# A change to a kernel

A Trainium2 kernel in raw Bass. Each change is traced through the code before it is run; then its result is given, and at the end why.

## The inputs

The reference program's inputs, by name, type and shape:

~~~text
L0_attn_input_states: float32 [2, 512, 512]
L0_attn_in_proj_w: float32 [18560, 512]
L0_attn_conv_w: float32 [10240, 1, 4]
L0_attn_conv_b: float32 [10240]
L0_attn_dt_bias: float32 [128]
L0_attn_A_log: float32 [128]
L0_attn_D: float32 [128]
L0_attn_norm_w: float32 [8192]
L0_attn_out_w: float32 [512, 8192]
L0_ffn_w1: float32 [1376, 512]
L0_ffn_w3: float32 [1376, 512]
L0_ffn_w2: float32 [512, 1376]
L0_ffn_lora_A1: float32 [16, 512]
L0_ffn_lora_B1: float32 [1376, 16]
L0_ffn_lora_A3: float32 [16, 512]
L0_ffn_lora_B3: float32 [1376, 16]
L0_ffn_lora_A2: float32 [16, 1376]
L0_ffn_lora_B2: float32 [512, 16]
~~~

## The kernel

This version passes the check below. Parts that the changes do not touch are left out, as marked.

~~~python
from contextlib import ExitStack
import concourse.bass as bass
from concourse import mybir
F32 = mybir.dt.float32
F32R = mybir.dt.float32r
ALU = mybir.AluOpType
ACT = mybir.ActivationFunctionType
P = 128
BATCH, SEQ, HID = 2, 512, 512
TOK = BATCH * SEQ
KT = HID // P
HEADS, HDIM, GROUPS = 128, 64, 8
# ... lines 13 to 16 left out
CHUNKS = TOK // P
SC = SEQ // P
# ... lines 19 to 25 left out
EPS = 1e-5
FAR = 1.0e38
QUARTERS = 4
QH = GH // QUARTERS
PIECE = KT * P
SQ = 32
QUADS = P // SQ
# ... lines 33 to 77 left out
ACT_ABS, ACT_EXP, ACT_SIG, ACT_LN = (2, 9), (3, 10), (4, 11), (5, 12)
ACT_ECUM = (6, 13)
ACT_CDEC = (8, 15)
def some(n):
    return not isinstance(n, int) or n > 0
def up_part(i):
    return i // UP_TILES, i % UP_TILES // 2, i % 2
def rows_of(m):
    return P if m < FT - 1 else FLAST
def build(nc, x_in, wp_in, ow_in, wdt_in, par_in, dt_bias_in, a_log_in,
          w1_in, w3_in, w2_in, la_in, lb_in, l2_in, out):
    rows_dram = nc.dram_tensor("cum_scratch", (CHUNKS, HEADS, P), F32, kind="Internal").ap()
# ... lines 90 to 95 stand in the diff
            return ctx.enter_context(nc.sbuf_tensor(name, shape, dt))
        def sem(name):
            return ctx.enter_context(nc.semaphore(name))
        x_h, x_l = sb("x_h", [P, KT, TOK], F32R), sb("x_l", [P, KT, TOK], F32R)
        acc = sb("acc", [P, CHUNKS, HID])
        ident, ones = sb("ident", [P, P]), sb("ones", [P, 1])
        ident_r = sb("ident_r", [P, P], F32R)
        minus_half, eps = sb("minus_half", [P, 1]), sb("eps", [P, 1])
        cdecT = sb("cdecT", [P, CHUNKS])
        stats = sb("stats", [P, CHUNKS, 6])
        moments = sb("moments", [P, CHUNKS, 2])
# ... lines 107 to 113 stand in the diff
        def under(name, shape):
            with nc.sbuf_tensor(name, shape, F32) as t:
                return t
        sgT = under("sgT", [P, BATCH, CT, SEQ])
        sgT_r = sc("sgT_r", [P, BATCH, CT, SEQ], F32R)
        x_ch = under("x_ch", [P, BATCH, CT, SEQ])
        x_chr = sc("x_chr", [P, BATCH, CT, SEQ], F32R)
        ow_h = sc("ow_h", [P, CT, HID], F32R)
        ow_raw = under("ow_raw", [P, CT, HID])
        ow_l = sc("ow_l", [P, CT, HID], F32R)
        w_h = sc("w_h", [P, WRING, PIECE], F32R)
# ... lines 125 to 129 left out
        ec_sq = under("ec_sq", [P, QUADS, CT, SQ])
# ... lines 131 to 139 left out
        gT_sq = under("gT_sq", [P, QUADS, CT, SQ])
# ... lines 141 to 192 left out
        expz = fix = late[:, TOK:2 * TOK]
        onep = dA = late[:, 2 * TOK:3 * TOK]
        sigz = late[:, 3 * TOK:4 * TOK]
        rows = x_ch[:, 1, :, :].rearrange("p k t -> p (k t)")
        dtT, elastT, ecumT, ncumT = [rows[:, k * TOK:(k + 1) * TOK] for k in range(4)]
        colsT = [t[:, h * 512:(h + 1) * 512] for t in (xw, state) for h in range(2)]
        wdt_raw = xdt[:, 0:PIECE]
        wdt_h, wdt_l = ow_h[:, CT - 1, :], ow_l[:, CT - 1, :]
        bank = [ctx.enter_context(nc.psum_tensor(f"bank{i}", [P, 512], F32)) for i in range(8)]
        xt_r = [b.bitcast(F32R) for b in bank[2:4]]
        pj, xt, yb, cbb, ob = bank[0:2], bank[2:4], bank[4:6], bank[6], bank[7]
# ... lines 204 to 211 stand in the diff
            return gates[:, c // SC, c % 2 * KT:c % 2 * KT + KT, 0:P]
        def norm_bank(k, c):
            if k == 0:
                return (xt + yb)[c % 4]
            return pj[0] if c == SC - 1 else xt[c % 2 if c < SC else 1]
        x_loaded = [sem(f"x_loaded{i}") for i in range(CHUNKS)]
        small_loaded = sem("small_loaded")
        wdt_loaded = sem("wdt_loaded")
        w_loaded = [sem(f"w_loaded{i}") for i in range(WRING)]
        ow_loaded = [sem(f"ow_loaded{j}") for j in range(CT)]
        unit_loaded = [sem(f"unit_loaded{b}") for b in range(BATCH)]
# ... lines 223 to 243 left out
        x_l_ready = sem("x_l_ready")
# ... lines 245 to 256 left out
        tap0_ready = sem("tap0_ready")
        tap_step = sem("tap_step")
        conv_ready = sem("conv_ready")
        silu_done = sem("silu_done")
        gate_done = sem("gate_done")
        early_gates = sem("early_gates")
        tx_done = sem("tx_done")
        x_turned = sem("x_turned")
        x_stored = [sem(f"x_stored{n}") for n in range(2)]
        x_fetched = sem("x_fetched")
        mt_done = sem("mt_done")
# ... lines 268 to 274 stand in the diff
        s_ready = sem("s_ready")
        xdt_ready = sem("xdt_ready")
        xw_ready = sem("xw_ready")
        xw_h_ready = sem("xw_h_ready")
        xw_l_ready = sem("xw_l_ready")
        z_done = sem("z_done")
        z_scaled = sem("z_scaled")
        b_tok_ready = sem("b_tok_ready")
        b_low_ready = sem("b_low_ready")
        y_ready = sem("y_ready")
        g_half = sem("g_half")
# ... lines 286 to 288 left out
        sum_ready = sem("sum_ready")
        gTh_ready = sem("gTh_ready")
        gTl_ready = sem("gTl_ready")
        mean_ready = sem("mean_ready")
# ... lines 293 to 334 left out
        cols_bank = xt + [ob]
# ... lines 336 to 362 left out
        def stored_no(K):
            return 16 * QUADS * ((K + 1) // 2)
        @block.sync
        def _(sp):
# ... lines 367 to 373 left out
            def load_ow(g, js):
                if some(g):
# ... lines 376 to 384 left out
            def load_decay(g, k, q):
                src = rows_dram[k].rearrange("(n h) t -> n (h t)", h=QH)[g * QUARTERS + q]
                sp.dma_start(decay[:, quarter(q), :].rearrange("p h t -> p (h t)"),
                             src.unsqueeze(0).broadcast_to([P, QH * P])).then_inc(decay_loaded[q], 16)
            def load_ec(g, k):
                for a in range(2):
                    src = ecum_dram[k, a].rearrange("(g n) t -> g (n t)", g=GROUPS)[g]
                    sp.dma_start(ec[a * HDIM:(a + 1) * HDIM, :, :].rearrange("p n t -> p (n t)"),
                                 src.unsqueeze(0).broadcast_to([HDIM, CT * P])).then_inc(ec_loaded, 16)
            def store_x(g, k):
                K = g * CHUNKS + k
                sp.wait_ge(x_turned, K)
                dst = xt_dram[K % 2].rearrange("(b t) (c f) -> c t b f", b=QUADS, c=QUADS)
                for q in range(QUADS):
                    sp.dma_start(dst[q], x_sq_of(k)[q * SQ:(q + 1) * SQ, :, :, :].rearrange("p b n t -> p b (n t)")
                                 ).then_inc(x_stored[K % 2], 16)
            def fetch_x(g, k):
                K = g * CHUNKS + k
# ... lines 403 to 408 stand in the diff
                             ncumT[:, seq(b)].rearrange("p (c t) -> p c t", c=SC)).then_inc(rows_stored, 16)
            def store_ecum(b):
                for a in range(2):
                    dst = ecum_dram.rearrange("c a m t -> a m c t")[a, :, b * SC:(b + 1) * SC, :]
                    src = ecumT[a:P:2, seq(b)].rearrange("p (c t) -> p c t", c=SC)
                    sp.dma_start(dst, src).then_inc(ecum_stored, 16)
            x_t = x_in.rearrange("(c p) n -> c p n", p=P)
            for c in range(CHUNKS):
                sp.dma_start(acc[:, c, :], x_t[c]).then_inc(x_loaded[c], 16)
                if c == SC - 1:
                    sp.dma_start(wdt_raw, wdt_in).then_inc(wdt_loaded, 16)
# ... lines 420 to 484 left out
            KEND = GROUPS * CHUNKS
            def load_up(i):
                _, m, w = up_part(i)
                n = KT * rows_of(m)
                sp.wait_ge(pj_done, up_no(i - WRING + 1))
                sp.dma_start(w_raw[:, i % WRING, 0:n], (w1_in, w3_in)[w][:, m * PIECE:m * PIECE + n]
                             ).then_inc(w_loaded[i % WRING], 16)
            def load_w2(m):
                sp.dma_start(w2_full[m], w2_in[0:rows_of(m), m, :]).then_inc(w2_loaded[m], 16)
            def first_up():
                sp.wait_ge(g_ready, LAST * CHUNKS + SC)
                sp.dma_start(lora[:, 0:LA_COLS], la_in).then_inc(lora_loaded, 16)
                sp.dma_start(lb_raw, lb_in).then_inc(lora_loaded, 16)
                for i in range(WRING - 1):
# ... lines 499 to 508 stand in the diff
                    if k == SC:
# ... lines 510 to 515 stand in the diff
                    load_up(WRING - 1)
                for p in LAST_PAIRS[k]:
                    if k == CHUNKS - 1 and p == LAST_PAIRS[k][-1]:
                        sp.wait_ge(g_ready, KEND)
                        sp.dma_start(b2_raw, l2_in[:, 0:HID]).then_inc(lora2_loaded, 16)
                        sp.dma_start(a2_raw, l2_in[:, HID:HID + FFN]).then_inc(lora2_loaded, 16)
                    load_up(2 * p + WRING)
# ... lines 523 to 528 stand in the diff
                for k in range(CHUNKS):
                    b, c = k // SC, k % SC
# ... lines 531 to 536 stand in the diff
                    if c == 0:
                        gu, bu = following(g, b)
                        if some(K):
                            sp.wait_ge(g_ready, K)
                        load_par(gu, bu)
                        load_unit(gu, bu)
                    if k == 0:
                        if some(g):
                            load_next_w(g - 1, False, 1, TILES - 1)
                            load_ow(g, range(OW_EARLY, OW_EARLY + 2))
                        else:
                            refill(TILES - 1)
                            load_next_w(g, last, b, tiles[0])
                            load_next_w(g, last, b, tiles[1])
                    if more:
# ... lines 552 to 557 stand in the diff
                        store_x(gn, kn)
                    else:
                        fetch_x(gn, kn)
                    if c == 0:
                        sp.wait_ge(x_stored[1], stored_no(K + 1))
                    if more and kn % SC > 0:
                        if some(n_across(gn, kn)):
                            sp.wait_ge(z_scaled, n_across(gn, kn))
                        load_ec(gn, kn)
                    if c == 0 and k > 0:
                        load_next_w(g, last, b - 1, TILES - 1)
                    elif c > 0 and tiles:
                        load_next_w(g, last, b, tiles[0] - 1)
                    first = not some(K)
# ... lines 572 to 577 stand in the diff
                        store_x(gn, kn + 1)
                    if k == 0 and not first:
                        load_ow(g, range(OW_EARLY + 2, CT))
                    for i in tiles[2 if first else 1:-1]:
                        load_next_w(g, last, b, i)
                    if k == CHUNKS - 1:
# ... lines 584 to 589 stand in the diff
            body(GROUPS - 1, True)
            sp.wait_ge(out_done, 2 * KEND)
            for m in range(W2RING + 1, FT):
                load_w2(m)
            sp.wait_ge(lora2_l_ready, 2)
            load_w2(W2RING)
            for i in range(2 * LAST_PAIRS[CHUNKS - 1][-1] + 2 + WRING, 2 * UP_TILES):
                load_up(i)
            out_t = out.rearrange("(c p) n -> c p n", p=P)
            for c in range(CHUNKS):
                sp.wait_ge(result_ready, c + 1)
                sp.dma_start(out_t[c], acc[:, c, :]).then_inc(out_stored, 16)
            sp.wait_ge(out_stored, 16 * CHUNKS)
        @block.gpsimd
        def _(pool):
            pool.memset(ident[:, :], 0.0).then_inc(pool_step, 1)
            pool.memset(ones[:, :], 1.0).then_inc(pool_step, 1)
            pool.memset(minus_half[:, :], -0.5).then_inc(pool_step, 1)
            pool.memset(eps[:, :], EPS).then_inc(pool_step, 1)
# ... lines 609 to 612 left out
            def norm_inverse(k, c):
                n = k * CHUNKS + c
                pool.wait_ge(moments_ready, n + 1)
                pool.tensor_tensor(inv_std[:, c:c + 1], moments[:, c, 1:2], eps[:, :], ALU.add).then_inc(var_ready, 1)
# ... lines 617 to 656 left out
            def square_sum(g, k):
                K = g * CHUNKS + k
                pool.wait_ge(sq_ready, K + 1)
                pool.tensor_tensor(y[:, 0:4, :], y[:, 0:4, :], y[:, 4:8, :], ALU.add).then_inc(sum_step, 1)
                pool.wait_ge(sum_step, 2 * K + 1)
                pool.tensor_tensor(y[:, 0:2, :], y[:, 0:2, :], y[:, 2:4, :], ALU.add).then_inc(sum_step, 1)
                pool.wait_ge(sum_step, 2 * K + 2)
                pool.tensor_tensor(y[:, 0, :], y[:, 0, :], y[:, 1, :], ALU.add).then_inc(sum_ready, 1)
            def inverse_root(g, k):
                K = g * CHUNKS + k
                pool.wait_ge(mean_ready, K + 1)
                pool.tensor_tensor(rstd[:, :], mean_sq[:, :], minus_half[:, :], ALU.pow).then_inc(rstd_ready, 1)
# ... lines 669 to 730 left out
            def body(g, last):
                for k in range(CHUNKS):
# ... lines 733 to 759 left out
                    if some(g * CHUNKS + k):
# ... lines 761 to 794 left out
        def _(act):
# ... lines 796 to 850 left out
            def copy_b(g, k):
                K = g * CHUNKS + k
                act.wait_ge(mt_done, K + 1)
                act.activation(b_tok_h[:, :], cbb[:, P:2 * P], ACT.Copy).then_inc(b_tok_ready, 1)
            def xw_high(g, k):
                if k % SC == SC - 1:
                    return
                act.wait_ge(xw_ready, n_state(g, k) + 1)
                act.activation(xw_h[:, :], xw[:, :], ACT.Copy).then_inc(xw_h_ready, 1)
            def gT_high(g, k):
                K, b, c = g * CHUNKS + k, k // SC, k % SC
                act.wait_ge(g_ready, K + 1)
                if some(K):
                    act.wait_ge(out_done, 2 * K)
                act.activation(gT_h[:, :, :], sgT[:, b, :, tok(c)], ACT.Copy).then_inc(gTh_ready, 1)
            def square(g, k):
# ... lines 867 to 873 stand in the diff
            for c in range(SC):
                norm_high(0, c)
                if c == 1:
                    act.wait_ge(wdt_loaded, 16)
                    act.activation(wdt_h, wdt_raw, ACT.Copy).then_inc(wdt_h_ready, 1)
            w_high(0, 0, 0)
            def absolute(b):
                act.wait_ge(dt_psum, b + 1)
                act.activation(absz[:, seq(b)], dt_bank[b][:, :], ACT.Abs, bias=dt_bias[:, :]).then_inc(act_head, 1)
            def decayed(b):
                act.wait_ge(dve_head, head_last(b))
# ... lines 885 to 956 left out
            KEND = GROUPS * CHUNKS
# ... lines 958 to 1040 left out
            def body(g, last):
                for k in range(CHUNKS):
# ... lines 1043 to 1085 left out
                    first = not some(g * CHUNKS + k)
                    if first:
# ... lines 1088 to 1093 left out
                    if first:
                        tile(tiles[2:3])
                    copy_b(gn, kn)
                    if k == 0:
                        if not first:
                            ow_high(g, OW_EARLY)
                        ow_high(g, OW_EARLY + 1)
                    if not first:
                        tile(tiles[1:2])
                    exps(gn, kn, 0)
                    if k == 0:
                        if not first:
# ... lines 1106 to 1114 left out
                    if not first:
                        tile(tiles[3:-1])
                    exps(gn, kn, 3)
                    if first:
                        tile(tiles[3:-1])
                    silus()
                    tile(tiles[-1:])
            body(0, False)
            for g in range(1, GROUPS - 1):
                body(g, False)
            body(GROUPS - 1, True)
            up_silu(10)
            norm_high(1, CHUNKS - 1)
            up_high(24)
# ... lines 1129 to 1135 stand in the diff
                up_silu(FT + m)
                for i in range(UP_TILES + 2 * m + LEAD, UP_TILES + 2 * m + LEAD + 2):
                    if i < 2 * UP_TILES:
                        up_high(i)
                if m < W2RING:
                    w2_high(m)
                if 0 < m <= FHID:
                    hid_high(m - 1)
            for m in range(FT):
                if m >= W2RING:
                    w2_high(m)
# ... lines 1147 to 1149 left out
        def _(dve):
# ... lines 1151 to 1169 left out
            def norm_low(k, c):
                dve.wait_ge(x_h_ready, k * CHUNKS + c + 1)
                dve.tensor_tensor(x_l[:, :, tok(c)], norm_bank(k, c)[:, :].rearrange("p (k t) -> p k t", k=KT),
                                  x_h[:, :, tok(c)].bitcast(F32), ALU.subtract).then_inc(x_l_ready, 1)
# ... lines 1174 to 1180 left out
            def step_log(b):
                v = seq(b)
                dve.wait_ge(act_head, ACT_EXP[b])
                step(dve.tensor_scalar(dtT[:, v], dt_bank[b][:, :], dt_bias[:, :], 0.0, ALU.add, ALU.max))
                n = step(dve.tensor_scalar(onep[:, v], expz[:, v], 1.0, None, ALU.add))
                assert n == head_u(b)
                after(n)
                step(dve.scalar_tensor_tensor(out=fix[:, v], in0=onep[:, v], scalar=-1.0, in1=expz[:, v],
                                              op0=ALU.add, op1=ALU.subtract))
            def step_size(b):
# ... lines 1191 to 1195 left out
                n = step(dve.tensor_tensor(dtT[:, v], dtT[:, v], fix[:, v], ALU.add))
                assert n == head_dt(b)
            def step_sums(b):
# ... lines 1199 to 1201 left out
                for c in range(b * SC, (b + 1) * SC):
                    n = step(dve.tensor_tensor_scan(ncumT[:, tok(c)], ones[:, :].broadcast_to([P, P]), dA[:, tok(c)],
                                                    0.0, ALU.mult, ALU.add))
# ... lines 1205 to 1235 left out
            def taps(gu, bu, i):
                u = 2 * gu + bu
                t = tile_at(u, i)[1]
                for s in range(1, TAPS):
# ... lines 1240 to 1244 left out
                    dve.scalar_tensor_tensor(out=conv(bu, t)[:, s:], in0=bank_of(u, i)[:, 0:SEQ - s], scalar=w,
                                             in1=conv(bu, t)[:, s:], op0=ALU.mult, op1=ALU.add
# ... lines 1247 to 1251 left out
            def scale_x(g, k):
# ... lines 1253 to 1255 left out
                if some(K):
# ... lines 1257 to 1263 left out
                if not some(K):
                    for h in range(2):
                        last = dve.tensor_tensor(per_head(xdt[:, half(h)]), per_head(xt[h][:, :]),
# ... lines 1267 to 1269 left out
                xs = xw.rearrange("p (a s n t) -> p a n s t", a=2, s=QUADS // 2, n=CT)
                xd = xdt.rearrange("p (n a s t) -> p a n s t", n=CT, a=2, s=QUADS // 2)
                dts = cols[:, b, DT, c, :].rearrange("p (n a) -> p a n", a=2)
                for a in range(2):
                    by = dts[:, a, :].unsqueeze(2).unsqueeze(3).broadcast_to([P, CT, QUADS // 2, SQ])
                    last = dve.tensor_tensor(xd[:, a, :, :, :], xs[:, a, :, :, :], by, ALU.mult)
                last.then_inc(xdt_ready, 1)
            def turn_x(g, k, K0):
# ... lines 1278 to 1280 left out
                if c == 1:
                    if some(K - 1):
                        dve.wait_ge(z_scaled, n_across(g, k))
                elif some(K0):
                    dve.wait_ge(out_done, 2 * K0)
                dve.transpose(x_sq_of(k).rearrange("p b n t -> p n b t"), x_ch[:, b, :, tok(c)]).then_inc(x_turned, 1)
            def scores(g, k, q):
                K = g * CHUNKS + k
                if q == 0:
                    dve.wait_ge(b_tok_ready, K + 1)
                    dve.tensor_tensor(b_tok_l[:, :], cbb[:, P:2 * P], b_tok_h[:, :].bitcast(F32), ALU.subtract).then_inc(b_low_ready, 1)
                dve.wait_ge(exp_ready, K * QUARTERS + q + 1)
                d = decay[:, quarter(q), :]
                dve.tensor_tensor(d, d, cbb[:, 0:P].unsqueeze(1).broadcast_to([P, QH, P]), ALU.mult).then_inc(s_ready, 1)
# ... lines 1295 to 1304 left out
            def add_skip(g, k):
                K, b, c = g * CHUNKS + k, k // SC, k % SC
                for n in range(CT):
# ... lines 1308 to 1310 left out
                    last = dve.scalar_tensor_tensor(out=ys, in0=x_ch[:, b, n, tok(c)], scalar=par[:, b, D0 + n:D0 + n + 1],
                                                    in1=ys, op0=ALU.mult, op1=ALU.add)
                last.then_inc(y_ready, 1)
            def gated(g, k):
                K, b, c = g * CHUNKS + k, k // SC, k % SC
                if c == 0:
                    dve.wait_ge(gate_done, gate_no(2 * g + b, CT))
                    if K == 0:
                        dve.wait_ge(early_gates, EARLY_GATES // 2)
                dve.wait_ge(y_ready, K + 1)
                for h in range(2):
                    s = sgT[:, b, h * 4:h * 4 + 4, tok(c)]
                    dve.tensor_tensor(s, yb[h][:, :].rearrange("p (n t) -> p n t", n=4), s, ALU.mult
                                      ).then_inc(g_ready if h else g_half, 1)
# ... lines 1325 to 1332 left out
            def add_state(g, k):
# ... lines 1334 to 1336 left out
                dve.wait_ge(st_done, n_state(g, k) + 1)
                if c > 0:
                    dve.wait_ge(state_faded, n_fade(g, k) + 1)
                if isinstance(g, int) and g == 0 and k == 0:
                    dve.wait_ge(cols_stored[2], 16)
                    dve.wait_ge(cols_stored[3], 16)
                for h in range(2):
                    if c > 0:
                        last = dve.tensor_tensor(state[:, half(h)], state[:, half(h)], xt[h][:, :], ALU.add)
                    else:
                        last = dve.tensor_copy(state[:, half(h)], xt[h][:, :])
# ... lines 1348 to 1355 stand in the diff
                dve.wait_ge(rstd_ready, K + 1)
                dve.scalar_tensor_tensor(out=acc[:, k, :], in0=ob[:, :], scalar=rstd[:, 0:1], in1=acc[:, k, :],
                                         op0=ALU.mult, op1=ALU.add).then_inc(acc_ready, 1)
            def copy_cols(b):
                for k in range(KINDS):
                    m = b * KINDS + k
                    dve.wait_ge(cols_psum, m + 1)
                    if m >= 4:
                        dve.wait_ge(cols_stored[m % 4], 16)
                    src = cols_bank[k][:, :].rearrange("p (c g h) -> p g c h", c=SC, g=GROUPS)
                    dst = colsT[m % 4].rearrange("p (g c h) -> p g c h", g=GROUPS, c=SC)
                    dve.tensor_copy(dst, src).then_inc(cols_out, 1)
# ... lines 1368 to 1410 left out
            def merge(m):
# ... lines 1412 to 1414 left out
                dve.tensor_tensor(w2_full[m], w2_full[m], (cbb, ob)[m % 2][0:r, :], ALU.add).then_inc(merged, 1)
# ... lines 1416 to 1422 left out
            def last_chunk(k):
                pairs = LAST_PAIRS[k]
                if k == SC:
                    turn_x(LAST, k + 2, LAST * CHUNKS + k)
                    add_skip(LAST, k)
                    add_state(LAST, k)
                    norm_apply(1, k - 1)
                    gated(LAST, k)
                    norm_low(1, k - 1)
                    scale_x(LAST, k + 1)
                    scale_across(LAST, k + 1)
                    lb_low()
                    low_low(0)
                    for q in range(QUARTERS):
# ... lines 1437 to 1448 stand in the diff
                if k < CHUNKS - 1:
                    scale_x(LAST, k + 1)
                norm_moments(1, k - 1)
                if k < CHUNKS - 1:
# ... lines 1453 to 1458 stand in the diff
                    gate_up(pairs[1])
                    norm_low(1, k - 1)
                else:
                    gate_up(pairs[1])
                    norm_low(1, k - 1)
                    lora2_low()
                    mean_square(LAST, k)
                    accumulate(LAST, k)
                    norm_moments(1, k)
                    norm_apply(1, k)
                    gate_up(pairs[1] + 1)
                    norm_low(1, k)
            def body(g, last):
                for k in range(CHUNKS):
# ... lines 1473 to 1475 left out
                    more, gn, kn = next_chunk(last, g, k)
                    def taps_of(ii):
                        for i in ii:
                            if TILE_ORDER[i][0] == "c":
                                taps(gu, bu, i)
                    if last and b == 1:
                        last_chunk(k)
                        continue
                    late = last and c == SC - 1
                    before = (g, k - 1) if k else (g - 1, CHUNKS - 1)
                    first = not some(g * CHUNKS + k)
# ... lines 1487 to 1492 stand in the diff
                        turn_x(g, k + 2, g * CHUNKS + k)
                    if c == SC - 1:
                        turn_x(gn, kn, g * CHUNKS + k)
                    add_skip(g, k)
                    if first:
                        gated(g, k)
                        add_state(g, k)
# ... lines 1500 to 1507 stand in the diff
                        turn_x(gn, kn + 1, g * CHUNKS + k)
                    if late:
                        norm_low(1, 0)
                        norm_low(1, 1)
                        accumulate(*before)
# ... lines 1513 to 1518 stand in the diff
                        norm_low(1, 2)
                        accumulate(g, k)
                        norm_moments(1, c)
                        continue
                    taps_of(tiles[:1])
                    if k == 0 and not first:
                        for j in range(OW_EARLY // 2):
                            ow_low(g, j)
                    if not first:
                        accumulate(*before)
                    scale_x(gn, kn)
                    if k == 0:
                        for j in range(OW_EARLY + 1 if first else OW_EARLY // 2, OW_EARLY + 2):
# ... lines 1532 to 1541 left out
                    if not first:
# ... lines 1543 to 1568 left out
            for c in range(CHUNKS):
                dve.wait_ge(f_psum, c + 1)
                dve.tensor_tensor(acc[:, c, :], bank[c][:, :], acc[:, c, :], ALU.add).then_inc(result_ready, 1)
        @block.tensor
        def _(pe):
# ... lines 1574 to 1579 left out
            def norm_transpose(k, c):
                pe.wait_ge(xn_ready, k * CHUNKS + c + 1)
                if k == 0 and c >= 4:
                    pe.wait_ge(x_l_ready, c - 3)
                if k == 1 and c == 2:
                    pe.wait_ge(x_l_ready, CHUNKS + 1)
# ... lines 1586 to 1589 left out
                if k == 1 and c > SC:
                    pe.wait_ge(x_l_ready, CHUNKS + c)
# ... lines 1592 to 1594 left out
            def project(gu, bu, i):
                u = 2 * gu + bu
                first = isinstance(u, int) and u == 0
                s = i % WRING
                pe.wait_ge(wl_ready, tile_no(u, i) + 1)
                if first and FIRST_WIDE <= i < FIRST_WIDE + 2:
                    pe.wait_ge(x_l_ready, i + 3)
                else:
                    back = 4 if first and i >= 2 * FIRST_WIDE or isinstance(u, int) and u == 1 and i < 2 else 2
                    if first and FIRST_WIDE + 2 <= i < 2 * FIRST_WIDE:
                        back = 4
                    tu, ti = (u, i - back) if i >= back else (u - 1, TILES + i - back)
                    if some(ti + 1) and (not first or i >= back):
                        kind, t = tile_at(tu, ti)
                        if kind == "c":
                            pe.wait_ge(conv_ready, conv_no(tu, t) + 1)
                        else:
                            pe.wait_ge(gate_done, gate_no(tu, t) + 1)
                split_product(bank_of(u, i)[:, :], [(w_h[:, s, tok(q)], w_l[:, s, tok(q)], x_h[:, q, seq(bu)], x_l[:, q, seq(bu)])
                                                for q in range(KT)]).then_inc(pj_done, 1)
            def turn_first():
                pe.wait_ge(silu_done, conv_no(0, CONV_TILES))
                for n in range(CT):
                    last = pe.transpose(xt_r[n // 4][:, tok(n % 4)], x_chr[:, 0, n, tok(0)], ident_r[:, :])
                last.then_inc(tx_done, 1)
            def match(g, k):
# ... lines 1621 to 1628 stand in the diff
                K, c = g * CHUNKS + k, k % SC
                pe.wait_ge(xdt_ready, K + 1)
                if c > 0:
                    pe.wait_ge(z_scaled, n_across(g, k) + 1)
                elif some(K):
                    pe.wait_ge(g_ready, K)
                else:
                    pe.wait_ge(gate_done, CT)
                for n in range(CT):
                    if n % 2 == 0:
                        pe.wait_ge(s_ready, K * QUARTERS + n // 2 + 1)
                    for a in range(2):
# ... lines 1641 to 1656 left out
                    if n % 4 == 3:
                        last.then_inc(z_done, 1)
            def new_state(g, k):
                K, c = g * CHUNKS + k, k % SC
                if c == SC - 1:
                    return
                pe.wait_ge(b_low_ready, K + 1)
                pe.wait_ge(xw_l_ready, n_state(g, k) + 1)
                if some(n_state(g, k)):
                    pe.wait_ge(state_ready, n_state(g, k))
                else:
# ... lines 1668 to 1675 stand in the diff
            def out_half(g, k, part):
                K, ns = g * CHUNKS + k, range(part * 4, part * 4 + 4)
                def low_weights():
                    for n in ns:
                        last = pe.matmul(ob[:, :], gT_h[:, n, :], ow_l[:, n, :], start=False, stop=(k == 0 and n == CT - 1))
                    return last
                def low_rows():
                    if part == 0:
                        pe.wait_ge(gTl_ready, K + 1)
                    for n in ns:
                        last = pe.matmul(ob[:, :], gT_l[:, n, :], ow_h[:, n, :], start=False, stop=(k > 0 and n == CT - 1))
                    return last
                if part == 0:
                    pe.wait_ge(gTh_ready, K + 1)
                    if some(K):
                        pe.wait_ge(acc_ready, K)
                if k == 0:
                    pe.wait_ge(owh_ready, g * CT + OW_EARLY * (part + 1))
                for n in ns:
                    pe.matmul(ob[:, :], gT_h[:, n, :], ow_h[:, n, :], start=(n == 0), stop=False)
                if k == 0:
                    low_rows()
                    pe.wait_ge(owl_ready, g * CT + OW_EARLY * (part + 1))
                    last = low_weights()
                else:
# ... lines 1701 to 1712 stand in the diff
                dst = dt_bank[b][:, :]
                pe.wait_ge(x_h_ready, SC * (b + 1))
                for q in range(KT):
                    pe.matmul(dst, wdt_h[:, tok(q)], x_h[:, q, seq(b)], start=(q == 0), stop=False)
                pe.wait_ge(wdt_l_ready, 1)
                for q in range(KT):
                    pe.matmul(dst, wdt_l[:, tok(q)], x_h[:, q, seq(b)], start=False, stop=False)
                pe.wait_ge(x_l_ready, SC * (b + 1))
                for q in range(KT):
                    last = pe.matmul(dst, wdt_h[:, tok(q)], x_l[:, q, seq(b)], start=False, stop=(q == KT - 1))
                last.then_inc(dt_psum, 1)
# ... lines 1724 to 1756 left out
            KEND = GROUPS * CHUNKS
            def low_product(b):
# ... lines 1759 to 1763 left out
                pe.wait_ge(x_l_ready, CHUNKS + SC * (b + 1))
# ... lines 1765 to 1780 left out
                split_product(pj[w][0:r, :], terms[KT // 2:], more=True, opens=False)
                if lora:
                    up_lora(i)
            def up_lora(i):
                b, m, w = up_part(i)
                pe.wait_ge(low_l_ready, 2 * b + 2)
                pe.matmul(pj[w][0:rows_of(m), :], lb[m], low[b][w], start=False, stop=True).then_inc(pj_done, 1)
            def second_lora(m):
                if m >= 2:
                    pe.wait_ge(merged, m - 1)
                pe.matmul((cbb, ob)[m % 2][0:rows_of(m), :], a2[m], b2, start=True, stop=True).then_inc(lora_psum, 1)
# ... lines 1792 to 1799 stand in the diff
                    match(LAST, k + 1)
                    norm_transpose(1, k - 1)
                    across(LAST, k + 1)
                    pe.wait_ge(la_l_ready, 1)
                    pe.wait_ge(gate_done, gate_no(2 * GROUPS - 1, CT))
                    low_product(0)
                    out_half(LAST, k, 0)
                    up(t, False)
                    pe.wait_ge(lb_l_ready, 1)
                    up_lora(t)
                    up(t + 1)
# ... lines 1811 to 1819 left out
                    out_half(LAST, k, 0)
                    up(t + 3)
                    out_half(LAST, k, 1)
                    norm_transpose(1, k - 1)
                    up(t + 4)
                    up(t + 5)
                else:
                    up(t)
                    up(t + 1)
                    up(t + 2)
                    norm_transpose(1, k - 1)
# ... lines 1831 to 1837 stand in the diff
            def body(g, last):
                for k in range(CHUNKS):
                    b, c = k // SC, k % SC
                    gu, bu = following(g, b)
                    tiles = slot(last, k)
                    more, gn, kn = next_chunk(last, g, k)
                    def projects(ii):
                        for i in ii:
                            project(gu, bu, i)
                    if last and b == 1:
                        last_chunk(k)
                        continue
                    first = not some(g * CHUNKS + k)
                    if first:
                        projects(tiles[1:2])
# ... lines 1853 to 1860 stand in the diff
                    if not first:
                        if last and c == SC - 1:
                            norm_transpose(1, 0)
                            norm_transpose(1, 1)
                        projects(tiles[:1])
                    if last and c == SC - 1:
                        match(gn, kn)
                        projects(tiles[1:-1])
                    else:
                        match(gn, kn)
                    if c == SC - 1:
                        if not last:
                            projects(tiles[1:])
# ... lines 1874 to 1880 stand in the diff
                    if not first:
                        projects(tiles[1:3])
                    out_half(g, k, 0)
                    if not first:
                        projects(tiles[3:-1])
                    if k == 0:
                        projects(tiles[-1:])
                        out_half(g, k, 1)
                    else:
                        out_half(g, k, 1)
                        projects(tiles[-1:])
            body(0, False)
            for g in range(1, GROUPS - 1):
# ... lines 1894 to 1900 stand in the diff
            pe.wait_ge(g_ready, KEND)
            low_product(1)
            up(UP_TILES, False)
            up(UP_TILES + 1, inner=UP_TILES)
            for m in range(1, FT):
                up(UP_TILES + 2 * m)
                up(UP_TILES + 2 * m + 1)
                if m + 1 < FT:
                    second_lora(m + 1)
            def second(m, c):
                r, t = rows_of(m), m % W2RING
# ... lines 1912 to 1931 left out
def kernel(**inputs):
# ... lines 1933 to 1947 left out
    wp = np.stack([(wx if kind == "c" else wg)[:, t] for kind, t in TILE_ORDER], axis=1)
# ... lines 1949 to 1988 left out
    args = [nc.dram_tensor(k, v.shape, mybir.dt.from_np(v.dtype), kind="ExternalInput").ap() for k, v in arrays.items()]
    args.append(nc.dram_tensor("out", (TOK, HID), F32, kind="ExternalOutput").ap())
# ... lines 1991 to 1993 left out
~~~

## The check

Each version is built for the chip and then run in the instruction-level simulator with its race detector on. The run must end, and the outputs must be finite and agree with the reference within bounds. A version can fail by a data race, a semaphore race, a deadlock, NaN or inf, wrong values, a read of memory that it has not written, or a refusal by the build. The simulator fills memory that was never written with NaN and refuses most reads of bytes that still belong to an earlier tile. The race detector takes semaphore waits and drains, with what follows from them, as order. Queue order serves between TensorE's matmuls and transposes, except in the row-tile case below; on another engine it does not order a compute instruction's write after an earlier compute instruction's read, whatever the distance. It also counts as data races, when nothing orders them, two engines on one PSUM bank and 32-partition quadrant, reads included; two matmuls from different row tiles of one tiling mode into one bank and quadrant; and two Pool instructions in which different Q7 cores both read or both write the same 16 partitions, the cores being counted from each operand's start partition. A wait on an engine's compute instruction covers its earlier compute instructions. Most reads of SBUF or PSUM bytes last written under another tensor's name are refused, padding included.

## Change 1, to the kernel above

~~~diff
--- before.py
+++ after.py
@@ -90,6 +90,7 @@
     ecum_dram = nc.dram_tensor("ecum_scratch", (CHUNKS, 2, HEADS // 2, P), F32, kind="Internal").ap()
     cols_dram = nc.dram_tensor("cols_scratch", (GROUPS, BATCH, P, UNIT_COLS), F32, kind="Internal").ap()
     xt_dram = nc.dram_tensor("xt_scratch", (2, P, GCH), F32, kind="Internal").ap()
+    sq_dram = nc.dram_tensor("sq_scratch", (2, P, QUADS), F32, kind="Internal").ap()
     cdec_dram = nc.dram_tensor("cdec_scratch", (BATCH, GROUPS, GH * SC), F32, kind="Internal").ap()
     with ExitStack() as ctx:
         def sb(name, shape, dt=F32):
@@ -107,7 +108,8 @@
         inv_std = sb("inv_std", [P, CHUNKS])
         dt_bias, a_log, a_pos = sb("dt_bias", [P, 1]), sb("a_log", [P, 1]), sb("a_pos", [P, 1])
         mean_sq, rstd = sb("mean_sq", [P, 1]), sb("rstd", [P, 1])
-        sb("align", [P, 112])
+        sq_part, sq_full = sb("sq_part", [P, QUADS]), sb("sq_full", [P, QUADS])
+        sb("align", [P, 104])
         scan_ctx = ExitStack()
         def sc(name, shape, dt=F32):
             return scan_ctx.enter_context(nc.sbuf_tensor(name, shape, dt))
@@ -204,8 +206,6 @@
         dt_bank = (cbb, ob)
         low_bank = (pj[1], yb[1])
         MIDDLE = (GROUPS - 1) * CHUNKS + SC - 1
-        def total_of(K):
-            return xt[1][:, 0:1] if K == MIDDLE else cbb[:, 2 * P:2 * P + 1]
         def normed(k, c, squares, gates):
             if k == 0:
                 return squares[:, c % 2 * KT:c % 2 * KT + KT, :]
@@ -268,7 +268,11 @@
         in_done = sem("in_done")
         st_done = sem("st_done")
         out_done = sem("out_done")
-        ss_done = sem("ss_done")
+        sq_turned = sem("sq_turned")
+        sq_summed = sem("sq_summed")
+        sq_stored = sem("sq_stored")
+        sq_fetched = sem("sq_fetched")
+        mean_step = sem("mean_step")
         decay_seen = sem("decay_seen")
         mask_ready = sem("mask_ready")
         exp_ready = sem("exp_ready")
@@ -403,6 +407,18 @@
                 sp.wait_ge(x_stored[K % 2], stored_no(K))
                 sp.wait_ge(st_done, n_state(g, k))
                 sp.dma_start(xw[:, :], xt_dram[K % 2]).then_inc(x_fetched, 16)
+            def store_squares(g, k):
+                K = g * CHUNKS + k
+                sp.wait_ge(sq_summed, K + 1)
+                sp.dma_start(sq_dram[K % 2], sq_part[:, :]).then_inc(sq_stored, 16)
+            def fetch_squares(g, k):
+                K = g * CHUNKS + k
+                sp.wait_ge(sq_stored, 16 * (K + 1))
+                if some(K):
+                    sp.wait_ge(mean_ready, K)
+                src = sq_dram[K % 2].rearrange("(c t) b -> b t c", c=QUADS)
+                for q in range(QUADS):
+                    sp.dma_start(sq_full[q * SQ:(q + 1) * SQ, :], src[q], allow_slow_non_contiguous=True).then_inc(sq_fetched, 16)
             def store_rows(b):
                 cs = slice(b * SC, (b + 1) * SC)
                 sp.dma_start(rows_dram[cs].rearrange("c h t -> h c t"),
@@ -499,10 +515,15 @@
                     load_up(i)
             def last_chunk(k):
                 K = LAST * CHUNKS + k
+                if k == CHUNKS - 1:
+                    store_squares(LAST, k - 1)
+                    fetch_squares(LAST, k - 1)
                 if k < CHUNKS - 1:
                     for q in range(QUARTERS):
                         sp.wait_ge(in_done, K * QUARTERS + q + 1)
                         load_decay(LAST, k + 1, q)
+                        if q == 1 and k > SC:
+                            store_squares(LAST, k - 1)
                     if k == SC:
                         store_x(LAST, k + 2)
                     fetch_x(LAST, k + 1)
@@ -510,6 +531,8 @@
                         sp.wait_ge(x_stored[1], stored_no(K + 1))
                     sp.wait_ge(z_scaled, n_across(LAST, k + 1))
                     load_ec(LAST, k + 1)
+                    if k > SC:
+                        fetch_squares(LAST, k - 1)
                     if k == SC + 1:
                         store_x(LAST, k + 2)
                 if k == SC:
@@ -523,6 +546,8 @@
                     load_up(2 * p + 1 + WRING)
                 if k == CHUNKS - 1:
                     sp.wait_ge(in_done, KEND * QUARTERS)
+                    store_squares(LAST, k)
+                    fetch_squares(LAST, k)
                     for m in range(W2RING):
                         load_w2(m)
             def body(g, last):
@@ -531,6 +556,7 @@
                     K = g * CHUNKS + k
                     tiles = slot(last, k)
                     more, gn, kn = next_chunk(last, g, k)
+                    before = (g, k - 1) if k else (g - 1, CHUNKS - 1)
                     if last and b == 1:
                         last_chunk(k)
                         continue
@@ -552,6 +578,8 @@
                         for q in range(QUARTERS):
                             sp.wait_ge(in_done, K * QUARTERS + q + 1)
                             load_decay(gn, kn, q)
+                            if q == 1 and some(K):
+                                store_squares(*before)
                     if c == 0:
                         store_x(g, k + 2)
                     if c == SC - 1:
@@ -572,6 +600,7 @@
                     if c == 1:
                         store_x(g, k + 2)
                     if not first:
+                        fetch_squares(*before)
                         load_next_w(g, last, b, tiles[0])
                     if c == SC - 1:
                         fetch_x(gn, kn)
@@ -584,6 +613,8 @@
                         load_ow(g + 1, range(OW_EARLY))
                     if last and k == SC - 1:
                         first_up()
+                        store_squares(g, k)
+                        fetch_squares(g, k)
             body(0, False)
             for g in range(1, GROUPS - 1):
                 body(g, False)
@@ -867,7 +898,7 @@
                 K, b, c = g * CHUNKS + k, k // SC, k % SC
                 act.wait_ge(g_ready, K + 1)
                 if some(K):
-                    act.wait_ge(ss_done, K)
+                    act.wait_ge(sq_summed, K)
                 act.activation(y[:, :, :], sgT[:, b, :, tok(c)], ACT.Square, scale=GCH ** -0.5).then_inc(sq_ready, 1)
             act.wait_ge(const_ready, 1)
             act.activation(ident_r[:, :], ident[:, :], ACT.Copy).then_inc(turn_ready, 1)
@@ -1129,7 +1160,7 @@
             up_high(25)
             low_high(1)
             act.wait_ge(out_done, 2 * KEND)
-            act.wait_ge(ss_done, KEND)
+            act.wait_ge(sq_summed, KEND)
             for m in range(FT):
                 if m == 0:
                     act.wait_ge(gTl_ready, KEND)
@@ -1348,8 +1379,19 @@
                 last.then_inc(state_ready, 1)
             def mean_square(g, k):
                 K = g * CHUNKS + k
-                dve.wait_ge(ss_done, K + 1)
-                dve.tensor_scalar(mean_sq[:, :], total_of(K), EPS, None, ALU.add).then_inc(mean_ready, 1)
+                dve.wait_ge(sq_fetched, 16 * QUADS * (K + 1))
+                dve.tensor_reduce(mean_sq[:, :], sq_full[:, :], mybir.AxisListType.X, ALU.add).then_inc(mean_step, 1)
+                dve.wait_ge(mean_step, K + 1)
+                dve.tensor_scalar(mean_sq[:, :], mean_sq[:, :], EPS, None, ALU.add).then_inc(mean_ready, 1)
+            def turn_squares(g, k):
+                K = g * CHUNKS + k
+                dve.wait_ge(sum_ready, K + 1)
+                dve.transpose(y[:, 1, :], y[:, 0, :]).then_inc(sq_turned, 1)
+                dve.wait_ge(sq_turned, K + 1)
+                if some(K):
+                    dve.wait_ge(sq_stored, 16 * K)
+                dve.tensor_reduce(sq_part[:, :], y[:, 1, :].rearrange("p (b t) -> p b t", b=QUADS),
+                                  mybir.AxisListType.X, ALU.add).then_inc(sq_summed, 1)
             def accumulate(g, k):
                 K = g * CHUNKS + k
                 dve.wait_ge(out_done, 2 * K + 2)
@@ -1437,12 +1479,13 @@
                         scores(LAST, k + 1, q)
                     gate_up(pairs[0])
                     return
+                turn_squares(LAST, k - 1)
                 gate_up(pairs[0] - 1)
                 fade(LAST, k)
                 add_skip(LAST, k)
                 add_state(LAST, k)
+                gated(LAST, k)
                 mean_square(LAST, k - 1)
-                gated(LAST, k)
                 if k == SC + 1:
                     turn_x(LAST, k + 2, LAST * CHUNKS + k)
                 accumulate(LAST, k - 1)
@@ -1453,6 +1496,8 @@
                     scale_across(LAST, k + 1)
                 gate_up(pairs[0])
                 norm_apply(1, k - 1)
+                if k == CHUNKS - 1:
+                    turn_squares(LAST, k)
                 if k < CHUNKS - 1:
                     for q in range(QUARTERS):
                         scores(LAST, k + 1, q)
@@ -1487,6 +1532,8 @@
                     if late:
                         norm_apply(1, 0)
                         norm_apply(1, 1)
+                    if not first:
+                        turn_squares(*before)
                     if k != 1:
                         fade(g, k)
                     if c == 0:
@@ -1500,8 +1547,8 @@
                         taps_of(tiles[2:3])
                     else:
                         add_state(g, k)
+                        gated(g, k)
                         mean_square(*before)
-                        gated(g, k)
                     if c == 1:
                         turn_x(g, k + 2, g * CHUNKS + k)
                     if c == SC - 1:
@@ -1513,6 +1560,7 @@
                         norm_moments(1, 2)
                         scale_x(gn, kn)
                         norm_apply(1, 2)
+                        turn_squares(g, k)
                         for q in range(QUARTERS):
                             scores(gn, kn, q)
                         mean_square(g, k)
@@ -1621,8 +1669,6 @@
                 K, b, c = g * CHUNKS + k, k // SC, k % SC
                 if some(K):
                     pe.wait_ge(s_ready, K * QUARTERS)
-                if some(K - 1):
-                    pe.wait_ge(mean_ready, K - 1)
                 pe.transpose(cbb[:, P:2 * P].bitcast(F32R), bcTr[:, b, 0, tok(c)], ident_r[:, :])
                 pe.matmul(cbb[:, 0:P], bcT[:, b, 0, tok(c)], bcT[:, b, 1, tok(c)], start=True, stop=True).then_inc(mt_done, 1)
             def inside(g, k):
@@ -1668,8 +1714,6 @@
                     pe.wait_ge(xdt_ready, 1)
                 if g == GROUPS - 1 and k in (SC, CHUNKS - 2):
                     pe.wait_ge(x_l_ready, CHUNKS + k - 1)
-                if K == MIDDLE + 1:
-                    pe.wait_ge(mean_ready, K)
                 for h in range(2):
                     last = split_product(xt[h][:, :], [(b_tok_h[:, :], b_tok_l[:, :], xw_h[:, half(h)], xw_l[:, half(h)])])
                 last.then_inc(st_done, 1)
@@ -1701,12 +1745,6 @@
                     low_weights()
                     last = low_rows()
                 last.then_inc(out_done, 1)
-            def square_total(g, k):
-                K = g * CHUNKS + k
-                pe.wait_ge(sum_ready, K + 1)
-                if K == MIDDLE:
-                    pe.wait_ge(x_l_ready, CHUNKS + 2)
-                pe.matmul(total_of(K), y[:, 0, :], ones[:, :], start=True, stop=True).then_inc(ss_done, 1)
             pe.wait_ge(const_ready, 1)
             pe.wait_ge(turn_ready, 1)
             def step_product(b):
@@ -1792,8 +1830,6 @@
             def last_chunk(k):
                 t = 2 * LAST_PAIRS[k][0]
                 inside(LAST, k)
-                if k > SC:
-                    square_total(LAST, k - 1)
                 new_state(LAST, k)
                 if k == SC:
                     project(LAST, 1, TILES - 1)
@@ -1831,7 +1867,6 @@
                     up(t + 3)
                     out_half(LAST, k, 0)
                     out_half(LAST, k, 1)
-                    square_total(LAST, k)
                     up(t + 4)
                     up(t + 5)
                     norm_transpose(1, k)
@@ -1853,8 +1888,6 @@
                     inside(g, k)
                     if first:
                         projects(tiles[2:3])
-                    if not first:
-                        square_total(*((g, k - 1) if k else (g - 1, CHUNKS - 1)))
                     new_state(g, k)
                     if first:
                         projects(tiles[3:4])
@@ -1874,7 +1907,6 @@
                         out_half(g, k, 0)
                         if last:
                             norm_transpose(1, 2)
-                            square_total(g, k)
                         out_half(g, k, 1)
                         continue
                     across(gn, kn)
@@ -1894,7 +1926,6 @@
                 body(g, False)
             body(GROUPS - 1, True)
             pe.wait_ge(lora2_l_ready, 2)
-            pe.wait_ge(mean_ready, KEND)
             pe.wait_ge(acc_ready, KEND)
             second_lora(0)
             second_lora(1)
~~~

### Trace

1. Hunks in order.
- DRAM scratch `sq_dram` (2, P, 4) is added.
- SBUF `sq_part` and `sq_full` [P, 4] are added, and `align` goes from 112 to 104 columns.
- `total_of` goes, and with it uses of `cbb[:, 2P]` and `xt[1][:, 0:1]`.
- `ss_done` is replaced by `sq_turned`, `sq_summed`, `sq_stored`, `sq_fetched` and `mean_step`.
- SP gains `store_squares` and `fetch_squares`, with calls in `last_chunk`, `body` and after `first_up()`.
- ACT waits `sq_summed` before it rewrites `y`, and again at the tail.
- DVE gets a new `mean_square` and `turn_squares`, and `gated` moves ahead of `mean_square`.
- PE loses `square_total`, its calls and three kinds of `mean_ready` waits.

2. Space and alignment. The new tensors take 2 * 4 * 4 = 32 bytes per partition, and `align` shrinks by 8 * 4 = 32 bytes. Later addresses stay about where they were.

3. Is the arithmetic right? `dve.transpose(y[:, 1, :], y[:, 0, :])` works in 32x32 blocks (the Trainium skill, VectorE: DVE Perf Modes). So y1[32a+i, 32b+j] = y0[32a+j, 32b+i]. The reduce over t gives `sq_part[32a+i, b]` = the sum over channel block a for token 32b+i. `fetch_squares` puts `sq_dram[32c+t, q]` in `sq_full[32q+t, c]`. Reducing over c gives the whole channel sum for token 32q+t. Example: token 37 is q=1, t=5, and it gathers rows 5, 37, 69 and 101 of column 1. The scale `GCH ** -0.5` is still in the square, and EPS is added afterwards. The values are right.

4. Hazards on `y`. Pool's last add reads `y[:, 1, :]`; `dve.wait_ge(sum_ready, K + 1)` stands before the transpose overwrites it. The reduce waits `sq_turned`, K+1. ACT's next square waits `sq_summed` at K, which is raised by the reduce that reads `y`. Nothing is open here.

5. Hazards on the small buffers. `sq_part` is rewritten after `sq_stored` 16K, a full count for K stores. `sq_full` is refilled after `mean_ready` K, which covers the previous reduce. Slot `sq_dram[K % 2]` is overwritten by store K after `sq_summed` K+1. On DVE `turn_squares(K)` follows `mean_square(K-1)`, which waited for 64K fetched, so fetch K-2 has landed. `mean_sq` is rewritten only after `accumulate` of the previous chunk waited `rstd_ready`, so Pool has read it.

6. Removed PE waits. `match` wrote `cbb` after `s_ready` 4K and `mean_ready` K-1. The remaining readers are `scores` and `copy_b`. `scores(q=0)` itself waits `b_tok_ready`, so `s_ready` 4K covers both. The MIDDLE read of `xt[1]` is gone, and `acc_ready` KEND still stands before `second_lora(0)`. No reader is left uncovered in the printed lines.

7. DMA queue progress: can SP reach each fetch without something that DVE does only after `mean_square`? In `body`, for a chunk that is not first, SP issues `store_squares(*before)` after q == 1 of the decay loads. It waits `sq_summed`, raised at the start of DVE's chunk by `turn_squares(*before)`. That is reachable.

8. Trip c == 0, g=0, k=4. SP runs `store_x(g, k + 2)` before the fetch. DVE issues `turn_x(g, k + 2, ...)` in its first part, ahead of `add_skip` and so ahead of `mean_square`. This one is satisfied.

9. Trip c == 3, g=0, k=3. `store_x(gn, kn)` waits for the turn of chunk 4, which DVE issues before `add_skip`. The second one, `store_x(gn, kn + 1)`, comes after the fetch in SP's order, and its turn comes after `mean_square` in DVE's. This matches too.

10. Trip c == 1, g=0, k=1, K=1, first false. The SP lines in order are:
`if c == 1: store_x(g, k + 2)`
`if not first: fetch_squares(*before)`
`store_x(0, 3)` begins with `sp.wait_ge(x_turned, K)` where its K is 3. The DVE lines in order are:
`add_state(g, k)`, `gated(g, k)`, `mean_square(*before)`
`if c == 1: turn_x(g, k + 2, ...)`
So the turn of chunk 3 sits behind `mean_square(0, 0)`, whose first line is `dve.wait_ge(sq_fetched, 16 * QUADS * (K + 1))`, that is 64. The four DMAs that raise it are issued by SP only after it passes the wait on `x_turned` 3.

11. Could `x_turned` be 3 by another way? `turn_x` raises it once per turned chunk. Chunk 0 is turned on PE by `turn_first`, with `tx_done`. DVE turns chunk 2 at k=0; chunk 1 must be turned in or before k=0, in lines that are left out. Chunks 4 and 5 are turned at k=3. The wait value equals the chunk index, so it counts chunks 1 to 3, and the third comes from exactly the blocked instruction. A surplus increment would have made every store wait one turn too weak.

12. Could `sq_fetched` reach 64 otherwise? Only `fetch_squares` increments it, and only SP issues that. At k=0 it is skipped by `if not first`, and `fetch_squares(0, 0)` has its only call in k=1. SP and DVE are each one in-order stream, so neither can step past its wait.

13. In the old code `mean_square` waited on PE's `ss_done`, raised after `inside` with no SP dependence on that chunk's turn, so the same DVE order was harmless. In `last_chunk` at k = SC+1 the fetch precedes `store_x(LAST, k + 2)`, so that path has no such cycle. The fault is in `body` alone, at k = 1 and likewise at k = 5.

14. Remaining place: the MIDDLE fetch stands after `first_up()`, whose printed wait is `g_ready` at LAST*8+4. `gated` precedes `mean_square` there. `load_up` needs projections that PE issues ahead of the old `square_total`. It looks reachable, but is never reached.

15. Weighing. Arithmetic, space and buffer ordering close. The cycle SP (`x_turned` 3) → DVE `turn_x(0, 3)` → `mean_square(0, 0)` (`sq_fetched` 64) → SP `fetch_squares(0, 0)` holds on every schedule, in the second chunk. No race or bad read was found before it. The forecast is a deadlock.

Verdict before the run: it deadlocks (chance of passing: 3 in 100).

### Result

The version deadlocked.

~~~text
DeadlockException: Deadlock detected!
simulate(): machine quiescent with 48 timeline(s) still parked — deadlock:
  core 0 I-14009: parked on SemWait { wait: SyncWait { sync_type: semaphore, id: 179, ant_name: Some("conv_ready"), wait_mode: sem_ge_imm, wait_value: Some(13), wait_reg: None }, receive_overhead_ns: 29 }
  core 0 I-213: parked on SemWait { wait: SyncWait { sync_type: semaphore, id: 184, ant_name: Some("x_turned"), wait_mode: sem_ge_imm, wait_value: Some(3), wait_reg: None }, receive_overhead_ns: 0 }
  core 0 I-2780: parked on SemWait { wait: SyncWait { sync_type: semaphore, id: 217, ant_name: Some("mean_ready"), wait_mode: sem_ge_imm, wait_value: Some(1), wait_reg: None }, receive_overhead_ns: 35 }
  core 0 I-5358: parked on SemWait { wait: SyncWait { sync_type: semaphore, id: 1
~~~

## Trying a fix

Step 10 has this fault: I-213, parked on `x_turned` 3, is SP's `store_x(0, 3)`. The `mean_ready` 1 wait fits Pool's `inverse_root(0, 0)`. `conv_ready` 13 is likely a follower; the message is cut. The repair must issue the fetch first, also at k = 5.

~~~diff
--- before.py
+++ after.py
@@ -598,8 +598,9 @@
                         load_next_w(g, last, b, tiles[0] - 1)
                     first = not some(K)
+                    if not first:
+                        fetch_squares(*before)
                     if c == 1:
                         store_x(g, k + 2)
                     if not first:
-                        fetch_squares(*before)
                         load_next_w(g, last, b, tiles[0])
                     if c == SC - 1:
~~~

`fetch_squares(0, 0)` now needs only `sq_stored` 16, whose store follows `turn_squares`, so `mean_square` can end and `turn_x(0, 3)` can release `store_x`. No count or byte moves. The risk is a later queue cycle: the last `fetch_squares(LAST, 7)` stands behind several `load_up` waits on `pj_done`, and Pool's left-out order around `inverse_root` may tie those to `mean_ready`. The printed lines show no such tie, so a pass is more likely than not. Chance of passing: 66 in 100.

The patched version passed the check.

The pass confirms that moving the fetch ahead of the store cures the cycle at k = 1 and k = 5, in the simulator; the patched version was not run on a chip. The feared queue cycle around `fetch_squares(LAST, 7)` did not appear; that doubt, like the reading of `conv_ready` 13, rested on left-out lines. No part of the change is given up. SP's `store_x(g, k + 2)` now also waits behind the fetch's waits. Moving DVE's `turn_x` ahead of `mean_square` is another place, untested.

## Why change 1 failed

The rule comes from the code's wait graph: an in-order queue must not wait ahead of a DMA for an instruction that stands behind that DMA's consumer. The Trainium skill's DMA page (DMA: Bandwidth & Descriptors) adds that a DMA's semaphore wait happens on the issuing sequencer before dispatch. Before the change, `mean_square` waited on PE's `ss_done`, raised with no SP dependence on that chunk's turn, so SP's wait for that turn did not matter to it. A chip would hang too (not run).

The trace in hindsight. The forecast was right. Step 10 decided it by setting SP's order beside DVE's at k=1; step 12 closed the way out by showing that `fetch_squares(0, 0)` has one call.

Step 11 rested on left-out lines for the turn of chunk 1. The park on `x_turned` at 3 confirms that the third turn never came. Step 14 left the fetch after `first_up()` at "looks reachable"; the patched version keeps it there and ends, which settles that doubt. The same pass supports, for the simulator, the closures in steps 3 to 9 on values, buffer order and queue progress.

To carry over. When an on-chip result is rerouted through DMAs issued by a busy queue, set that queue's order of waits beside the consuming engine's order. Look, chunk by chunk, for a wait ahead of the new DMA that only an instruction behind the new consumer can meet.
